# A change to a kernel

A Trainium2 kernel in raw Bass. Each change is traced through the code before it is run; then its result is given, and at the end why.

## The inputs

From the reference program:

~~~python
kernel_name = 'mk_prb_d2_jaxref_r8_4bf721'
~~~

The reference program's inputs, by name, type and shape:

~~~text
L0_attn_x: float32 [2, 1024, 512]
L0_attn_Wqkv: float32 [512, 384]
L0_attn_bqkv: float32 [384]
L0_attn_Wo: float32 [128, 512]
L0_attn_bo: float32 [512]
L0_ffn_W_res: float32 [16, 512]
L0_ffn_W_pre: float32 [4, 512]
L0_ffn_W_post: float32 [4, 512]
L0_ffn_H_res_base: float32 [4, 4]
L0_ffn_H_pre_base: float32 [4]
L0_ffn_H_post_base: float32 [4]
L0_ffn_gate: float32 [1]
L0_ffn_W_branch: float32 [128, 128]
L1_attn_Wq: float32 [4096, 512]
L1_attn_Wk_down: float32 [256, 512]
L1_attn_Wv_down: float32 [256, 512]
L1_attn_Wk_up: float32 [1024, 256]
L1_attn_Wv_up: float32 [1024, 256]
L1_attn_Wo: float32 [512, 4096]
L1_ffn_weight: float32 [512, 512]
L1_ffn_lora_A: float32 [8, 512, 16]
L1_ffn_lora_B: float32 [8, 16, 512]
L1_ffn_gw1: float32 [32, 512]
L1_ffn_gb1: float32 [32]
L1_ffn_ln_gamma: float32 [32]
L1_ffn_ln_beta: float32 [32]
L1_ffn_gw2: float32 [8, 32]
L1_ffn_gb2: float32 [8]
~~~

## The kernel

This version passes the check below. Parts that the changes do not touch are left out, as marked.

~~~python
from contextlib import ExitStack
import numpy as np
import concourse.bass as bass
from concourse import mybir
F32 = mybir.dt.float32
F32R = mybir.dt.float32r
BF16 = mybir.dt.bfloat16
ALU = mybir.AluOpType
ACT = mybir.ActivationFunctionType
AX = mybir.AxisListType
P = 128
B, S, HID = 2, 1024, 512
N = B * S
NT = N // P
TB = S // P
CH = HID // P
D = 128
LN_EPS = 1e-5
RMS_EPS = 1.1920929e-07
NS = 4
NZ = NS * NS
NLOG = NZ + 2 * NS
TAU = 0.1
SINKHORN_ITERS = 50
SINKHORN_CHUNK = 25
LATER_CHUNK = 20
PARTS, EARLY_HALVES = 2, 32
HEADS, KV_HEADS = 32, 8
REP = HEADS // KV_HEADS
# ... lines 30 to 33 left out
EXP, TOPK, RANK = 8, 2, 16
GH = 4 * EXP
# ... lines 36 to 40 left out
class Shared:
    def __init__(self, nc):
        self.nc, self.own, self.cleared = nc, [], []
    def semaphore(self, name):
        self.own.append(self.nc.alloc_semaphore(name))
        return self.own[-1]
    def end_stage(self):
        while self.cleared:
            self.nc.release_semaphore(self.cleared.pop())
# ... lines 50 to 53 left out
XT, WQ, WO, REST, SCALING, KEPT = 34, 66, 82, 98, 202, 204
def placed(nc, name, kb, shape, dt=F32):
    return nc.alloc_sbuf_tensor_at(name, shape, dt, offset=BASE + int(kb * 1024))
class Column:
    def __init__(self, nc, kb, end):
        self.nc, self.at, self.end = nc, kb, end
# ... lines 60 to 65 left out
def mm3(pe, out, terms, start=True, stop=True):
    n = len(terms)
    for i, (wh, wl, xh, xl) in enumerate(terms):
        pe.matmul(out, wh, xh, start=start and i == 0, stop=False)
        pe.matmul(out, wh, xl, start=False, stop=False)
        last = pe.matmul(out, wl, xh, start=False, stop=stop and i == n - 1)
    return last
def f32(ap):
    return ap.bitcast(F32)
# ... lines 75 to 78 left out
def turned_part(x):
    return x.rearrange("p t i j -> p t j i")
def part_of(x, k):
    return x[:, k * (TB // PARTS):(k + 1) * (TB // PARTS)]
def wide_rows(x):
    return x.unsqueeze(3).to_broadcast([P, x.shape[1], NS, NS])
def wide_cols(x):
    return x.unsqueeze(2).to_broadcast([P, x.shape[1], NS, NS])
def layer0_project(nc, a, m, bank):
    with ExitStack() as ctx:
        def sem(name):
            return m.semaphore(name)
        xT0_h, xT0_l = placed(nc, "xT0_h", XT, [P, CH, N], F32R), placed(nc, "xT0_l", WQ, [P, CH, N], F32R)
        wqkv = m.xn0[:, NT - 3:NT, :].rearrange("p t c -> p (t c)").rearrange("p (c f) -> p c f", c=CH)
        weights = Column(nc, 162, 178)
        wqkv2_h, wqkv2_l = weights("wqkv2_h", [P, CH, 3 * D], F32R), weights("wqkv2_l", [P, CH, 3 * D], F32R)
        wlog, lgT = weights("wlog", [P, CH, P]), weights("lgT0", [NLOG, 512])
        logs = Column(nc, 190, 194)
# ... lines 97 to 108 left out
        xn, x1 = m.xn0, m.acc
        Z, K, T = m.sk_z, m.sk_k, m.mix
# ... lines 111 to 119 left out
        head_done, k_ok = sem("a_head"), sem("a_k")
        scaled, summed, factor_ok = ([sem(f"a_{n}{i}") for i in range(PARTS)] for n in ("scaled", "summed", "factor"))
        TQ = 4
# ... lines 123 to 144 left out
        def _(pool):
            pool.memset(m.ident[:], 0.0).then_inc(const, 1)
# ... lines 147 to 168 left out
            def add_bo(t):
                pool.tensor_tensor(x1[:, t, :], x1[:, t, :], bo, ALU.add).then_inc(bo_ok, 1)
# ... lines 171 to 185 left out
            pool.wait_ge(k_ok, 1)
            for half in range(EARLY_HALVES):
                for k in range(PARTS):
                    factor = wide_rows(part_of(m.sk_row, k)) if half % 2 else wide_cols(part_of(m.sk_col, k))
                    pool.wait_ge(factor_ok[k], half + 1)
                    pool.tensor_tensor(part_of(T, k), part_of(K, k), factor, ALU.mult).then_inc(scaled[k], 1)
# ... lines 192 to 195 left out
        def _(dve):
            done = 0
            def after(ins):
                nonlocal done
                done += 1
                ins.then_inc(head_done, 1)
                dve.wait_ge(head_done, done)
            def stat(t):
                dve.bn_stats(st[:, t, :], x1[:, t, :]).then_inc(st_done, 1)
# ... lines 205 to 260 left out
            between = {0: [(stat, 12)], 1: [(stat, 13)], 2: [(low_xT, 8)], 3: [(stat, 14)], 4: [(low_xT, 9), (stat, 15)], 5: [(aggregate, 3)],
                       7: [(low_xT, 10)], 9: [(low_xT, 11)], 10: [(norm, 12)], 11: [(norm, 13)], 12: [(norm, 14)], 13: [(norm, 15)],
                       14: [(low_xT, 12)], 15: [(low_xT, 13)], 17: [(post, 2)], 18: [(low_xT, 14)], 20: [(low_xT, 15)], 29: [(post, 3)]}
            for half in range(EARLY_HALVES):
                for k in range(PARTS):
                    by = turned_part(part_of(T, k)) if half % 2 else part_of(T, k)
                    dve.wait_ge(scaled[k], half + 1)
                    dve.tensor_reduce(part_of(m.sk_sum, k), by, AX.X, ALU.add).then_inc(summed[k], 1)
                    dve.wait_ge(summed[k], half + 1)
                    dve.reciprocal(part_of(m.sk_col if half % 2 else m.sk_row, k), part_of(m.sk_sum, k)).then_inc(factor_ok[k], 1)
# ... lines 271 to 274 left out
        def _(act):
# ... lines 276 to 279 left out
            act.activation(wlogT_h[:], wlog[:], ACT.Copy).then_inc(wl_hi, 1)
            act.activation(wqkv2_h[:], wqkv, ACT.Copy).then_inc(wq_hi, 1)
            def high_xT(*tiles):
                for t in tiles:
                    act.wait_ge(xT_mm, t + 1)
                    act.activation(xT0_h[:, :, t * P:t * P + P], turn_bank(t)[:].rearrange("p (c t) -> p c t", c=CH),
                                   ACT.Copy).then_inc(xT_hi, 1)
            def take_lg(n):
# ... lines 288 to 290 left out
                act.activation(lgT[:], bank[5][0:NLOG, :], ACT.Copy).then_inc(lgT_ok, 1)
            def take_q(n):
# ... lines 293 to 295 left out
                act.activation(m.q0[:, 512 * n:512 * n + 512], bank[2][:], ACT.Identity, bias=bq[:, 0:1], scale=SCALE).then_inc(qk_ok, 1)
            def take_k(n):
                act.wait_ge(job_mm, 3 * n + 2)
                act.activation(m.k0[:, 512 * n:512 * n + 512], bank[3][:], ACT.Identity, bias=bqkv[:, 1:2]).then_inc(qk_ok, 1)
# ... lines 300 to 304 left out
            def take_v(n):
                act.wait_ge(v_mm, n + 1)
                act.activation(m.v0[:, TQ * n:TQ * n + TQ, :], bank[6][:].rearrange("p (t d) -> p t d", t=TQ),
                               ACT.Copy).then_inc(v_ok, 1)
# ... lines 309 to 313 left out
            act.activation(K[:], Z[:], ACT.Exp).then_inc(k_ok, 1)
            for k in range(PARTS):
                act.activation(part_of(m.sk_col, k), part_of(m.sk_lcol, k), ACT.Exp).then_inc(factor_ok[k], 1)
# ... lines 317 to 343 left out
        def _(pe):
            pe.wait_ge(const, 5)
            def turn_x(*tiles):
                for t in tiles:
# ... lines 348 to 350 left out
                    for c in range(CH):
                        last = pe.transpose(turn_bank(t)[:, c * P:(c + 1) * P], xn[:, t, c * P:(c + 1) * P], m.ident[:])
                    last.then_inc(xT_mm, 1)
            def product(bk, wh, wl, out, n):
                cols = slice(512 * n, 512 * n + 512)
                pe.wait_ge(xT_lo, TQ * (n + 1))
                return mm3(pe, bk, [(wh[:, c, out], wl[:, c, out], xT0_h[:, c, cols], xT0_l[:, c, cols]) for c in range(CH)])
            def logits(n):
# ... lines 359 to 362 left out
                product(bank[5][:], wlogT_h, wlogT_l, slice(0, P), n).then_inc(lgj_mm, 1)
            def job(n, k):
# ... lines 365 to 370 left out
                product(bank[2 + k][:], wqkv2_h, wqkv2_l, slice(k * D, k * D + D), n).then_inc(job_mm, 1)
            def turn_v(n):
# ... lines 373 to 375 left out
                for k in range(TQ):
                    last = pe.transpose(bank[6][:, k * D:k * D + D], vT[:, k * P:k * P + P], m.ident[:])
                last.then_inc(v_mm, 1)
            def turn_lg(n):
# ... lines 380 to 382 left out
                for k in range(TQ):
                    last = pe.transpose(log_place(n)[:, k * NLOG:(k + 1) * NLOG], lgT[:, k * P:k * P + P], m.ident[0:NLOG, 0:NLOG])
                last.then_inc(lg_mm, 1)
# ... lines 386 to 419 left out
def layer0_mix(nc, a, m, bank, bank2):
    with ExitStack() as ctx:
        def sem(name):
            return m.semaphore(name)
        sb = Column(nc, 196, SCALING)
        UQ = 4
        UNITS = NT // UQ
        Z, K = m.sk_z, m.sk_k
        T, rw, gate = m.mix, m.rw, m.gate
        sm, row, col, lrow, lcol = m.sk_sum, m.sk_row, m.sk_col, m.sk_lrow, m.sk_lcol
        rws, rwm = sb("rw_s", [P, NT, 2]), sb("rw_m", [P, NT, 2])
        probs = placed(nc, "probs0", XT, [P, 2, UQ, S])
        shares = placed(nc, "shares", WQ, [P, UQ, NS, D])
        y = placed(nc, "y", 154, [P, NT, D])
        PT_SLOTS = 3
        turned = Column(nc, 162, 178)
        pT, oT = turned("pT0", [P, PT_SLOTS, 512]), turned("oT0", [P, 512])
        wbr, wo0 = turned("wbr", [P, D]), turned("wo0", [P, HID])
        bo = sb("bo0", [1, HID])
        nmax, rsum, rinv = sb("nmax0", [P, NT]), sb("rsum0", [P, NT]), sb("rinv0", [P, NT])
        xn, x1 = m.xn0, m.acc
        w_in, gate_in, gate_ok, later = sem("b_w_in"), sem("b_gate_in"), sem("b_gate"), sem("b_later")
        chain, rw_exp = sem("b_chain"), sem("b_rwexp")
        scaled, summed, factor_ok = ([sem(f"b_{n}{i}") for i in range(PARTS)] for n in ("scaled", "summed", "factor"))
        k_ok, factors, logs_ok, z_ok, mix_ok = sem("b_k"), sem("b_factors"), sem("b_logs"), sem("b_z"), sem("b_mix")
        xp_ok, xp_mm, xpT_ok, y_mm, y_ok = (sem("b_" + n) for n in ("xp", "xpmm", "xpT", "ymm", "y"))
        s_mm, smax, p_exp, p_inv = (sem("b_" + n) for n in ("smm", "smax", "pexp", "pinv"))
# ... lines 447 to 457 stand in the diff
            sp.dma_start(gate[:, 0:1], a["gate"]).then_inc(gate_in, 16)
            sp.dma_start(wbr[:], a["w_branch"]).then_inc(w_in, 16)
            sp.dma_start(wo0[:], a["w_out0"]).then_inc(w_in, 16)
            sp.dma_start(bo[:], a["small0"][0:1, 3 + NLOG:SMALL0]).then_inc(w_in, 16)
            sp.wait_ge(m.copied, 16 * m.COPIES)
            for (_, low), src in zip(m.right[0], (m.gw1_s, m.la_s, m.lb_s, m.wf_s, m.dn_s)):
                sp.dma_start(f32(low[:]), src).then_inc(m.ffn_in, 16)
            sp.dma_start(m.xn_s, xn[:, TB:NT, :]).then_inc(later, 16)
            sp.wait_ge(y_ok, 4)
            sp.dma_start(m.y_s, y[:, TB:NT, :]).then_inc(later, 16)
# ... lines 468 to 483 stand in the diff
            def after(ins):
                nonlocal done
                done += 1
                ins.then_inc(chain, 1)
                dve.wait_ge(chain, done)
            pq = m.logits[:, :, NZ:NLOG].rearrange("p t (k n) -> p t k n", k=2)
            wide = lambda x: x[:].unsqueeze(3).to_broadcast([P, NT, 2, NS])
            def weights_max(_):
                after(dve.tensor_reduce(rwm[:], pq, AX.X, ALU.max))
                after(dve.tensor_tensor(rw[:], pq, wide(rwm), ALU.subtract))
                assert done == RW_MAX
            def weights(_):
                dve.wait_ge(rw_exp, 1)
                after(dve.tensor_reduce(rws[:], rw[:], AX.X, ALU.add))
                after(dve.reciprocal(rwm[:], rws[:]))
                after(dve.tensor_tensor(rw[:], rw[:], wide(rwm), ALU.mult))
                assert done == RW_DONE
            def gates(_):
                dve.wait_ge(gate_ok, 1)
                after(dve.tensor_scalar(gate[:, 1:2], gate[:, 1:2], 1.0, None, ALU.add))
                after(dve.reciprocal(gate[:, 2:3], gate[:, 1:2]))
                after(dve.tensor_scalar(gate[:, 3:4], gate[:, 2:3], -1.0, 1.0, ALU.mult, ALU.add))
                assert done == GATE
            def later_head(_):
                z = m.z1[:]
                after(dve.tensor_scalar(z, m.logits[:, TB:NT, 0:NZ].rearrange("p t (i j) -> p t i j", i=NS), 1.0 / TAU, None, ALU.mult))
                after(dve.tensor_reduce(m.sm1[:], z, AX.X, ALU.max))
                after(dve.tensor_tensor(z, z, wide_rows(m.sm1[:]), ALU.subtract))
                after(dve.tensor_reduce(m.lcol1[:], turned_part(z), AX.X, ALU.max))
                after(dve.tensor_tensor(z, z, wide_cols(m.lcol1[:]), ALU.subtract))
                assert done == LATER_HEAD
            def maximum(t):
                dve.wait_ge(s_mm, t + 1)
                dve.tensor_reduce(nmax[:, t:t + 1], bank2[2 + 2 * (t % 2)], AX.X, ALU.max, negate=True).then_inc(smax, 1)
            def invert(t):
                dve.wait_ge(p_exp, t + 1)
                dve.reciprocal(rinv[:, t:t + 1], rsum[:, t:t + 1]).then_inc(p_inv, 1)
# ... lines 521 to 558 stand in the diff
            mix = ours.rearrange("p t i j -> p t (i j)")
# ... lines 560 to 566 stand in the diff
                    for t in tiles:
                        if j == NS:
                            dve.wait_ge(y_ok, t // 4 + 1)
                        dve.wait_ge(*ready[t])
                        for i in range(NS):
                            into = x1[:, t, i * D:i * D + D]
                            dve.scalar_tensor_tensor(out=into, in0=xn[:, t, j * D:(j + 1) * D] if j < NS else y[:, t, :],
                                                     scalar=T[:, t, i, j:j + 1] if j < NS else rw[:, t, 1, i:i + 1], in1=into,
                                                     op0=ALU.mult, op1=ALU.add).then_inc(mixed, 1)
                        mixes += NS
                        ready[t] = mixed, mixes
                        for step, unit_tile in between.pop(at, ()):
# ... lines 579 to 613 stand in the diff
                        if qt == 0:
                            take_y(unit - 1)
                        for j in TURNS[qt]:
                            n = TB * (unit - 1) + j
                            act.wait_ge(t_mm, n + 1)
# ... lines 619 to 660 stand in the diff
                pe.wait_ge(xp_ok, UQ * NS * (n + 1))
                if n:
                    pe.wait_ge(t_ok, TB * n)
                for k in range(UQ):
                    for j in range(NS):
                        last = pe.matmul(bank[0][:, k * P:(k + 1) * P], shares[:, k, j, :], m.ident[:], start=j == 0, stop=j == NS - 1)
                last.then_inc(xp_mm, 1)
            def branch(n):
                pe.wait_ge(xpT_ok, n + 1)
# ... lines 670 to 686 stand in the diff
                            if n >= 2:
                                pe.wait_ge(t_ok, n - 1)
                            for k in range(UQ):
                                ins = pe.transpose(bank[n % 2][:, k * P:(k + 1) * P], probs[:, (unit - 1) % 2, k, j * P:(j + 1) * P], m.ident[:])
                            ins.then_inc(t_mm, 1)
                        if qt == 0:
                            if unit == 1:
                                pe.wait_ge(w_in, 48)
                            branch(unit - 1)
                            pe.wait_ge(p_exp, UQ * unit)
                            turn(0)
                            pe.wait_ge(y_ok, unit)
                            turn(1)
                        for j in WEIGHS[qt]:
                            n = TB * (unit - 1) + j
                            pe.wait_ge(t_ok, n + 1)
                            if j == 0 and unit > 1:
                                pe.wait_ge(x1_ok, UQ * (unit - 1))
                            pe.matmul(bank[6][:], m.v0[:, bp * TB + j, :], pT[:, n % PT_SLOTS, :], start=j == 0,
# ... lines 706 to 720 stand in the diff
                    e = (NS + 1) * n + j
# ... lines 722 to 728 stand in the diff
        def sem(name):
            return m.semaphore(f"c{b}_{name}")
        def at(name, kb, shape, dt=F32):
            return placed(nc, f"{name}{b}", kb, shape, dt)
        first, final = b == 0, b == B - 1
        TQ, HALVES = 4, 2
        x1 = m.acc[:, TB * b:TB * b + TB, :]
        xT_h, xT_l = m.xT[b][:, 0], m.xT[b][:, 1]
        RIGHT = m.right[b]
        (gw1_h, gw1_l), (la_h, la_l), (lb_h, lb_l), (wf_h, wf_l), (dn_h, dn_l) = RIGHT
        up_h, up_l = at("up_h", 98, [P, 2, LC, KVW], F32R), at("up_l", 114, [P, 2, LC, KVW], F32R)
        cmp_h, cmp_l = at("cmp_h", 130, [P, 2 * LC, S], F32R), at("cmp_l", 146, [P, 2 * LC, S], F32R)
        SLOTS = 4
        xn, st_kv = at("xn1", 162, [P, TB, HID]), at("kv_out", 162, [P, SLOTS, 2, 512], F32R)
        tmpT = at("tmpT", 190, [P, S])
        tmpT_first = at("tmpT_first", 178, [P, S])
        dn_parts = tuple(x[:].rearrange("p c (g k e) -> p c g k e", g=KV_HEADS, k=2) for x in (dn_h, dn_l))
        col = Column(nc, 194, KEPT)
        sb = lambda name, shape, dt=F32: col(f"{name}{b}", shape, dt)
# ... lines 748 to 755 left out
        gates, score, rev = sb("gates", [P, TB, EXP]), sb("score", [P, TB, EXP]), sb("rev", [P, TB, EXP])
# ... lines 757 to 765 left out
        st_done, mv_done, var_eps, rstd_ok, xn_ok = sem("st"), sem("mv"), sem("var"), sem("rstd"), sem("xn")
# ... lines 767 to 769 left out
        chain, hvar, hrstd, diff, ediff, cnt_mm = (sem(n) for n in ("chain", "hvar", "hrstd", "diff", "ediff", "cnt"))
# ... lines 771 to 784 left out
        def _(sp):
            sp.dma_start(small[:], a["small1"]).then_inc(w_in, 16)
            if first:
# ... lines 788 to 791 left out
                for k, (high, low) in enumerate(RIGHT):
                    sp.dma_start(m.parts[k][:, 0], f32(high[:])).then_inc(parts_out, 16)
                    sp.dma_start(m.parts[k][:, 1], f32(low[:])).then_inc(parts_out, 16)
                sp.wait_ge(w_lo, 16)
                for k, up in enumerate((up_h, up_l)):
                    sp.dma_start(m.up_parts[:, k], f32(up[:])).then_inc(parts_out, 16)
            else:
                for k in (3, 0, 1, 4, 2):
                    for j, part in enumerate(RIGHT[k]):
                        sp.dma_start(f32(part[:]), m.parts[k][:, j]).then_inc(p_in[k], 16)
                for k, up in enumerate((up_h, up_l)):
                    sp.dma_start(f32(up[:]), m.up_parts[:, k]).then_inc(p_in[5], 16)
            for w, (kind, i, n) in enumerate(ups):
# ... lines 805 to 817 left out
                if w == 2:
                    if first:
                        sp.wait_ge(lr_ok, HALVES)
                        sp.dma_start(m.tmp_s, tmpT[:]).then_inc(spilled, 16)
                    else:
                        sp.dma_start(tmpT_first[:], m.tmp_s).then_inc(tmp_in, 16)
            for i in range(SLOTS):
                sp.wait_ge(stored[i], 16 * len(range(i, len(ups), SLOTS)))
            if first:
                sp.wait_ge(parts_out, 16 * 12)
                sp.wait_ge(spilled, 16)
        @block.gpsimd
        def _(pool):
            pool.memset(mhalf[:], -0.5).then_inc(const, 1)
            for e in range(EXP):
                pool.memset(rev[:, :, e:e + 1], float(EXP - e)).then_inc(const, 1)
            pool.wait_ge(const, 1 + EXP)
            def split_low(high, low):
# ... lines 836 to 842 stand in the diff
                pool.wait_ge(mv_done, TQ * (n + 1))
                pool.tensor_scalar(veps[:, cols], mv[:, cols, 1], 1.0, LN_EPS, ALU.mult, ALU.add).then_inc(var_eps, 1)
                pool.wait_ge(var_eps, n + 1)
                pool.tensor_tensor(rstd[:, cols], veps[:, cols], mhalf[:, cols], ALU.pow).then_inc(rstd_ok, 1)
            if first:
                for high, low in ((gw1_h, gw1_l), (la_h, la_l), (dn_h, dn_l), (lb_h, lb_l)):
                    split_low(high[:], low[:])
                for kv in range(2):
                    pool.wait_ge(p_in[kv], 16)
                    for c in range(LC):
                        for k in range(2):
                            ks = slice(512 * k, 512 * k + 512)
                            pool.tensor_tensor(up_h[:, kv, c, ks], f32(up_l[:, kv, c, ks]), m.zero[:].to_broadcast([P, 512]), ALU.add).then_inc(w_hi, 1)
                            pool.wait_ge(w_hi, 4 * kv + 2 * c + k + 1)
                            pool.tensor_tensor(up_l[:, kv, c, ks], f32(up_l[:, kv, c, ks]), f32(up_h[:, kv, c, ks]), ALU.subtract).then_inc(w_lo, 1)
                pool.wait_ge(bo_in, 16)
                for t in range(TB, NT):
# ... lines 860 to 865 left out
        def latent_parts(d, bk):
            pr, n = downs[d]
            for half in range(2):
                for odd in range(2):
                    rows = slice(odd * 64, odd * 64 + 64)
                    cols = slice((2 * pr + half) * P + n * 64, (2 * pr + half) * P + n * 64 + 64)
# ... lines 872 to 874 left out
        def _(dve):
            def stats(n):
                for t in range(TQ * n, TQ * n + TQ):
                    dve.bn_stats(stat[:, t, :], x1[:, t, :]).then_inc(st_done, 1)
# ... lines 879 to 881 left out
            def norm(t):
                dve.wait_ge(rstd_ok, t // TQ + 1)
                dve.wait_ge(mv_done, t // TQ * TQ + TQ)
                dve.tensor_scalar(xn[:, t, :], x1[:, t, :], mv[:, t, 0:1], rstd[:, t:t + 1], ALU.subtract,
                                  ALU.mult).then_inc(xn_ok, 1)
            def low_xT(t):
                dve.wait_ge(xT_hi, t + 1)
                cols = slice(t * P, t * P + P)
                dve.tensor_tensor(xT_l[:, :, cols], bank[t % 2][:].rearrange("p (c t) -> p c t", c=CH),
                                  f32(xT_h[:, :, cols]), ALU.subtract).then_inc(xT_lo, 1)
            def add_main(t):
                dve.wait_ge(main_mm, t + 1)
                dve.wait_ge(xn_ok, t + 1)
                dve.tensor_tensor(x1[:, t, :], x1[:, t, :], bank[MAIN_BANKS[t % 2]][:], ALU.add).then_inc(main_ok, 1)
# ... lines 896 to 898 left out
            def low_latent(d):
                dve.wait_ge(dn_hi, d + 1)
                for high, low, src in latent_parts(d, bank[DOWN_BANKS[d % 3]]):
                    last = dve.tensor_tensor(low, src, f32(high), ALU.subtract)
                last.then_inc(dn_ok, 1)
# ... lines 904 to 908 left out
            def after(ins):
                nonlocal steps
                steps += 1
                ins.then_inc(chain, 1)
                dve.wait_ge(chain, steps)
# ... lines 914 to 916 left out
            def gating():
                dve.wait_ge(h_ok, HALVES)
                after(dve.tensor_reduce(hstat[:, 0, :], h[:], AX.X, ALU.add))
# ... lines 920 to 924 left out
                after(dve.tensor_reduce(hstat[:, 1, :], hs[:], AX.X, ALU.add))
# ... lines 926 to 936 left out
                for e in range(EXP):
                    yield
                    after(dve.tensor_tensor(hs[:], h[:], gw2[:, e, :].unsqueeze(1).to_broadcast([P, TB, GH]), ALU.mult))
                    after(dve.tensor_reduce(gates[:, :, e], hs[:], AX.X, ALU.add))
                yield
                after(dve.tensor_tensor(gates[:], gates[:], gb2.unsqueeze(1).to_broadcast([P, TB, EXP]), ALU.add))
                for k in range(TOPK):
                    after(dve.tensor_reduce(top[:, k, :], gates[:], AX.X, ALU.max))
                    after(dve.tensor_tensor(score[:], gates[:], bc(top[:, k, :]), ALU.is_ge))
                    yield
                    after(dve.tensor_tensor(score[:], score[:], rev[:], ALU.mult))
                    after(dve.tensor_reduce(best[:], score[:], AX.X, ALU.max))
                    yield
                    after(dve.tensor_tensor(pick[:, :, k, :], score[:], bc(best[:]), ALU.is_equal))
                    if k + 1 < TOPK:
                        after(dve.scalar_tensor_tensor(out=gates[:], in0=pick[:, :, k, :], scalar=-1e38, in1=gates[:],
# ... lines 953 to 995 left out
            if final:
# ... lines 997 to 1003 left out
                for n in range(2 * HALVES):
# ... lines 1005 to 1011 left out
                    if n == 2:
                        dve.wait_ge(lr_ok, HALVES)
# ... lines 1014 to 1025 left out
        def _(act):
            def high_xT(t):
                act.wait_ge(xT_mm, t + 1)
                act.activation(xT_h[:, :, t * P:t * P + P], bank[t % 2][:].rearrange("p (c t) -> p c t", c=CH),
                               ACT.Copy).then_inc(xT_hi, 1)
            def hidden(n):
# ... lines 1032 to 1036 left out
                act.activation(tmpT[:, 512 * n:512 * n + 512], bank[3][:], ACT.Copy).then_inc(lr_ok, 1)
            def high_latent(d):
                act.wait_ge(dn_mm, d + 1)
                for high, _, src in latent_parts(d, bank[DOWN_BANKS[d % 3]]):
                    last = act.activation(high, src, ACT.Copy)
                last.then_inc(dn_hi, 1)
# ... lines 1043 to 1053 left out
            for w in range(len(ups)):
# ... lines 1055 to 1058 left out
                act.activation(st_kv[:, slot, 0, :], bank[UP_BANKS[w % 6]], ACT.Copy).then_inc(kv_hi, 1)
                if w == GATE_EXP:
                    act.wait_ge(diff, 1)
                    act.activation(tg[:, 1, :], best[:], ACT.Exp).then_inc(ediff, 1)
            if final:
                for n in range(2 * HALVES):
# ... lines 1065 to 1067 left out
                    act.activation(m.tw_h[:], m.tw[:], ACT.Copy).then_inc(tw_hi, 1)
        @block.tensor
        def _(pe):
            def turn_x(t):
# ... lines 1072 to 1074 left out
                for c in range(CH):
                    last = pe.transpose(bank[t % 2][:, c * P:(c + 1) * P], xn[:, t, c * P:(c + 1) * P], m.ident[:])
                last.then_inc(xT_mm, 1)
# ... lines 1078 to 1100 left out
            def turn_h(n):
# ... lines 1102 to 1104 left out
                for k in range(TQ):
                    last = pe.transpose(bank[7][:, k * GH:(k + 1) * GH], hT[:, k * P:(k + 1) * P], m.ident[0:GH, 0:GH])
                last.then_inc(ht_mm, 1)
# ... lines 1108 to 1119 left out
            def up(w):
                kind, i, n = ups[w]
                if w == 0:
                    pe.wait_ge(dn_ok, len(downs))
                    pe.wait_ge(lr_ok, HALVES)
                    pe.wait_ge(h_ok, HALVES)
# ... lines 1126 to 1129 left out
                if kind == "k":
                    if first and i == 0 and n in (0, 4):
                        pe.wait_ge(w_lo, 11 + n // 4)
                    ks, ts = slice(n * D, n * D + D), slice(i * 512, i * 512 + 512)
# ... lines 1134 to 1161 left out
            if final:
                pe.wait_ge(diff, 2)
                pe.matmul(bank[4][:, 0:TOPK * EXP], m.ones[:], m.counts[:, 0], start=True, stop=True).then_inc(cnt_mm, 1)
                for n in range(2 * HALVES):
# ... lines 1166 to 1170 left out
                    for k in range(TQ):
                        last = pe.transpose(bank[0][:, k * P:(k + 1) * P], m.wexp[:, k, :, :].rearrange("p e r -> p (e r)"), m.ident[:])
                    last.then_inc(wx_mm, 1)
# ... lines 1174 to 1176 left out
                    for t in range(TQ * n, TQ * n + TQ):
# ... lines 1178 to 1181 left out
                        mm3(pe, bank[MAIN_BANKS[t % 2]][:], [(m.tw_h[:, ts], m.tw_l[:, ts], lb_h[:], lb_l[:])]).then_inc(lora_mm, 1)
def layer1_attention(nc, a, m, bank, bank2, out, b):
    with ExitStack() as ctx:
        def sem(name):
            return m.semaphore(f"{name}{b}")
# ... lines 1187 to 1198 left out
        PT_SLOTS = 3
        pT = sb("pT", [P, PT_SLOTS, 2, REP * P], F32R)
        oT = sb("oT", [P, 2, 2, REP * P], F32R)
        free = sb("free", [P, 4])
        nmax, rsum, rinv = (sb(n, [P, TB, REP]) for n in ("nmax", "rsum", "rinv"))
# ... lines 1204 to 1206 left out
        s_mm, s_max, p_exp, p_inv, p_ok, p_last = (sem("e_" + n) for n in ("s_mm", "s_max", "p_exp", "p_inv", "p_ok", "p_last"))
# ... lines 1208 to 1211 left out
        if mixes_later:
            later_x, later_y, product = sb("later_x", [P, HID]), sb("later_y", [P, D]), sb("product", [P, NS, D])
            later_in, mixed = sem("e_later_in"), sem("e_mixed")
            scaled, summed, factor_ok = sem("e_scaled"), sem("e_summed"), sem("e_factor")
            logs_ok, z_ok, k_ok, share, share_ok = (sem("e_" + n) for n in ("logs", "z", "k", "share", "share_ok"))
# ... lines 1217 to 1228 left out
            def factors(half):
# ... lines 1230 to 1251 left out
        def steps(last):
# ... lines 1253 to 1270 left out
            def scores(u, h, behind=2, then=2, maximum=0):
                emit("scores", u, h)
                if maximum:
                    later(maximum, "max", u, h)
                else:
                    order.append(("max", u, h))
                later(maximum + behind, "probs", u, h)
                later(maximum + behind + then, "norm", u, h)
# ... lines 1279 to 1352 left out
        def _(sp):
# ... lines 1354 to 1364 left out
            def loads(it, g, mixed_now=()):
# ... lines 1366 to 1374 left out
                sp.wait_ge(s_mm, it * SC + SC)
# ... lines 1376 to 1403 left out
        def _(pool):
# ... lines 1405 to 1412 left out
            def mixing(t):
                x = m.acc[:, TB * (b + 1) + t, :].rearrange("p (i c) -> p i c", i=NS)
                pool.wait_ge(later_in, 32 * (t + 1))
                for j in range(NS + 1):
# ... lines 1417 to 1421 left out
                    pool.tensor_tensor(product[:], stream.unsqueeze(1).to_broadcast([P, NS, D]),
                                       weight.unsqueeze(2).to_broadcast([P, NS, D]), ALU.mult).then_inc(mixed, 1)
                    pool.wait_ge(mixed, n + 1)
                    pool.tensor_tensor(x, x, product[:], ALU.add).then_inc(mixed, 1)
                    yield
            def body(it, last, beside=iter(())):
                for kind, *arg in steps(last):
# ... lines 1429 to 1434 left out
                    if kind == "norm" and arg[1] < REP - 1:
# ... lines 1436 to 1438 left out
                        pool.tensor_tensor(p, p, rinv[:, u, h:h + 1].to_broadcast([P, (TB - u) * P]), ALU.mult).then_inc(p_ok, 1)
# ... lines 1440 to 1446 left out
                    if mixes_later and it == recentred and (kind, *arg) == ("heads", 0):
                        pool.wait_ge(k_ok, 1)
# ... lines 1449 to 1451 left out
            def scaling(half):
                pool.wait_ge(factor_ok, factors(half))
                pool.tensor_tensor(T1, m.k1[:], over_rows(m.row1) if half % 2 else over_cols(m.col1), ALU.mult).then_inc(scaled, 1)
# ... lines 1455 to 1469 left out
        def _(dve):
# ... lines 1471 to 1475 left out
            def factor(half):
                dve.wait_ge(scaled, half + 1)
                by = T1 if half % 2 == 0 else T1.rearrange("p t i j -> p t j i")
                dve.tensor_reduce(m.sm1[:], by, AX.X, ALU.add).then_inc(summed, 1)
                dve.wait_ge(summed, half + 1)
                dve.reciprocal((m.col1 if half % 2 else m.row1)[:], m.sm1[:]).then_inc(factor_ok, 1)
            def recentre():
                dve.wait_ge(logs_ok, 2)
                dve.tensor_tensor(m.z1[:], m.z1[:], over_rows(m.lrow1), ALU.add).then_inc(z_ok, 1)
                dve.wait_ge(z_ok, 1)
                dve.tensor_tensor(m.z1[:], m.z1[:], over_cols(m.lcol1), ALU.add).then_inc(z_ok, 1)
                dve.memset(m.col1[:], 1.0).then_inc(factor_ok, 1)
            def finish():
                mix = T1.rearrange("p t i j -> p t (i j)")
                dve.wait_ge(factor_ok, factors(halves))
                dve.tensor_tensor(T1, m.k1[:], over_rows(m.row1), ALU.mult).then_inc(share, 1)
                dve.wait_ge(share, 1)
                dve.tensor_tensor(T1, T1, over_cols(m.col1), ALU.mult).then_inc(share, 1)
                dve.wait_ge(share, 2)
                dve.tensor_scalar(mix, mix, m.gate[:, 2:3], None, ALU.mult).then_inc(share, 1)
                dve.wait_ge(share, 3)
                dve.tensor_scalar(mix[:, :, 0:NZ:NS + 1], mix[:, :, 0:NZ:NS + 1], m.gate[:, 3:4], None, ALU.add).then_inc(share_ok, 1)
            def body(it, last):
                for kind, *arg in steps(last):
# ... lines 1500 to 1506 left out
                    if kind == "max":
                        h = arg[1]
                        off, n, _ = columns(u)
                        dve.wait_ge(s_mm, it * SC + (REP * u + h + 1))
                        dve.sem_inc(s_seen, 1)
                        row = bank2[2 * (h % 2)][:, off:off + n]
# ... lines 1513 to 1588 left out
        def _(pe):
# ... lines 1590 to 1594 left out
            def body(it, last):
                for kind, *arg in steps(last):
                    u = arg[0]
                    if kind == "scores":
# ... lines 1599 to 1610 left out
                        qs = slice(i * P, i * P + P)
# ... lines 1612 to 1669 left out
def program(nc, a, out):
    with ExitStack() as ctx:
        psum = ctx.enter_context(nc.psum_tensor("psum", [P, 8 * 512], F32))
        bank = [psum[:, 512 * i:512 * i + 512] for i in range(8)]
# ... lines 1674 to 1677 left out
        m.ident, m.ones, m.zero = consts("ident", [P, P]), consts("ones", [P, P]), consts("zero", [P, 1])
# ... lines 1679 to 1686 left out
        m.mix, m.rw = kept("mix", [P, NT, NS, NS]), kept("rw", [P, NT, 2, NS])
# ... lines 1688 to 1703 left out
        m.ffn_in, m.ffn_hi, m.copied = (ctx.enter_context(nc.semaphore(n)) for n in ("ffn_in", "ffn_hi", "copied"))
# ... lines 1705 to 1707 left out
        m.q0, m.k0, m.v0 = placed(nc, "q0", 130, [P, N]), placed(nc, "k0", 138, [P, N]), placed(nc, "v0", 146, [P, NT, D])
        m.logits = placed(nc, "logits", 194, [P, NT, NLOG])
        m.xT, m.wq, m.wo, m.right = [], [], [], []
# ... lines 1711 to 1778 left out
~~~

## The check

Each version is built for the chip and then run in the instruction-level simulator with its race detector on. The run must end, and the outputs must be finite and agree with the reference within bounds. A version can fail by a data race, a semaphore race, a deadlock, NaN or inf, wrong values, a read of memory that it has not written, or a refusal by the build. The simulator fills memory that was never written with NaN and refuses most reads of bytes that still belong to an earlier tile.

## Change 1, to the kernel above

~~~diff
--- before.py
+++ after.py
@@ -447,11 +447,13 @@
         t_mm, t_ok, pv_mm = (sem("b_" + n) for n in ("tmm", "t", "pv"))
         o_ok, wo_mm, x1_ok, mixed = (sem("b_" + n) for n in ("o", "womm", "x1", "mixed"))
         part_ok, part_mm, added = sem("b_part"), sem("b_partmm"), sem("b_added")
-        RW_MAX, RW_DONE, GATE, LATER_HEAD = 2, 5, 8, 13
+        RW_MAX, RW_DONE, GATE, LATER_HEAD = 2, 6, 9, 14
         TURNS, WEIGHS = ((0, 1, 2), (3, 4), (5, 6), (7,)), ((0,), (1, 2), (3, 4), (5, 6, 7))
-        FIRST_MAX, PER_UNIT = 3, 17
-        BY_ACT, SHARE_SLOTS = range(TB - 3, TB), UQ
-        CHUNKS = (SINKHORN_ITERS - SINKHORN_CHUNK - EARLY_HALVES // 2, SINKHORN_CHUNK)
+        FIRST_MAX, PER_UNIT, HALVES = 7, 20, 2 * SINKHORN_ITERS - EARLY_HALVES
+        BY_ACT, SHARE_SLOTS = range(TB - 3, TB), 8
+        slots = placed(nc, "slots", XT, [P, SHARE_SLOTS, NS, D])
+        def out_bank(t):
+            return bank[(7, 6, 0, 1)[t % UQ] if t >= NT - UQ else 7 - t % 2][:]
         block = ctx.enter_context(nc.Block())
         @block.sync
         def _(sp):
@@ -468,16 +470,13 @@
             sp.wait_ge(later, 32)
         @block.gpsimd
         def _(pool):
-            for part, count in enumerate(CHUNKS):
-                if part:
-                    pool.wait_ge(k_ok, 1)
-                have = 2 * CHUNKS[0] * part + part + 1
-                with pool.Fori(0, count) as it:
-                    for half in range(2):
-                        for k in range(PARTS):
-                            factor = wide_rows(part_of(row, k)) if half else wide_cols(part_of(col, k))
-                            pool.wait_ge(factor_ok[k], it * 2 + (have + half))
-                            pool.tensor_tensor(part_of(T, k), part_of(K, k), factor, ALU.mult).then_inc(scaled[k], 1)
+            pool.wait_ge(k_ok, 1)
+            with pool.Fori(0, HALVES // 2) as it:
+                for half in range(2):
+                    for k in range(PARTS):
+                        factor = wide_rows(part_of(row, k)) if half else wide_cols(part_of(col, k))
+                        pool.wait_ge(factor_ok[k], it * 2 + (1 + half))
+                        pool.tensor_tensor(part_of(T, k), part_of(K, k), factor, ALU.mult).then_inc(scaled[k], 1)
         @block.vector
         def _(dve):
             done = 0
@@ -521,38 +520,35 @@
             def add_heads(t):
                 dve.wait_ge(wo_mm, t + 1)
                 dve.wait_ge(p_inv, t + 1)
-                dve.scalar_tensor_tensor(out=x1[:, t, :], in0=bank[7 - t % 2][:], scalar=rinv[:, t:t + 1], in1=x1[:, t, :],
+                dve.scalar_tensor_tensor(out=x1[:, t, :], in0=out_bank(t), scalar=rinv[:, t:t + 1], in1=x1[:, t, :],
                                          op0=ALU.mult, op1=ALU.add).then_inc(x1_ok, 1)
-            between = {0: [(weights_max, 0)], 2: [(weights, 0)], 5: [(gates, 0)], 9: [(later_head, 0)]}
-            for t in range(NT):
-                at = FIRST_MAX + PER_UNIT * (t // UQ)
-                k = t % UQ
-                between.setdefault(at + 4 * k, []).append((maximum, t))
-                between.setdefault(at + 4 * k + 3, []).append((invert, t))
-                between.setdefault(at + PER_UNIT + (14 if t // UQ < UNITS - 1 else 5) + k, []).append((add_heads, t))
+            between = {0: [(weights, 0)], 1: [(maximum, 2)], 3: [(maximum, 3)], 4: [(gates, 0)], 5: [(later_head, 0)],
+                       6: [(invert, t) for t in range(UQ)]}
+            for t in range(UQ, NT):
+                at = FIRST_MAX + PER_UNIT * (t // UQ - 1) + 5 * (t % UQ)
+                between.setdefault(at, []).append((maximum, t))
+                between.setdefault(min(at + 7, HALVES - 1), []).append((invert, t))
+            for t in range(NT - UQ):
+                between.setdefault(FIRST_MAX + PER_UNIT * (t // UQ + 1) + (1, 1, 3, 4)[t % UQ], []).append((add_heads, t))
+            weights_max(0)
+            dve.wait_ge(logs_ok, 2)
+            after(dve.tensor_tensor(Z[:], Z[:], wide_rows(lrow[:]), ALU.add))
+            dve.tensor_tensor(Z[:], Z[:], wide_cols(lcol[:]), ALU.add).then_inc(z_ok, 1)
             for k in range(PARTS):
-                dve.sem_inc(factor_ok[k], 1)
-            for part, count in enumerate(CHUNKS):
-                before = 2 * CHUNKS[0] * part
-                if part:
-                    dve.wait_ge(logs_ok, 2)
-                    after(dve.tensor_tensor(Z[:], Z[:], wide_rows(lrow[:]), ALU.add))
-                    dve.tensor_tensor(Z[:], Z[:], wide_cols(lcol[:]), ALU.add).then_inc(z_ok, 1)
-                    for k in range(PARTS):
-                        dve.memset(part_of(col, k), 1.0).then_inc(factor_ok[k], 1)
-                for half in range(before, before + 2 * count):
-                    for k in range(PARTS):
-                        by = turned_part(part_of(T, k)) if half % 2 else part_of(T, k)
-                        dve.wait_ge(scaled[k], half + 1)
-                        dve.tensor_reduce(part_of(sm, k), by, AX.X, ALU.add).then_inc(summed[k], 1)
-                        dve.wait_ge(summed[k], half + 1)
-                        dve.reciprocal(part_of(col if half % 2 else row, k), part_of(sm, k)).then_inc(factor_ok[k], 1)
-                    for step, t in between.pop(half, ()):
-                        step(t)
+                dve.memset(part_of(col, k), 1.0).then_inc(factor_ok[k], 1)
+            maximum(0)
+            maximum(1)
+            for half in range(HALVES):
                 for k in range(PARTS):
-                    dve.wait_ge(factor_ok[k], before + part + 1 + 2 * count)
-                if part == 0:
-                    dve.sem_inc(factors, 1)
+                    by = turned_part(part_of(T, k)) if half % 2 else part_of(T, k)
+                    dve.wait_ge(scaled[k], half + 1)
+                    dve.tensor_reduce(part_of(sm, k), by, AX.X, ALU.add).then_inc(summed[k], 1)
+                    dve.wait_ge(summed[k], half + 1)
+                    dve.reciprocal(part_of(col if half % 2 else row, k), part_of(sm, k)).then_inc(factor_ok[k], 1)
+                for step, t in between.pop(half, ()):
+                    step(t)
+            for k in range(PARTS):
+                dve.wait_ge(factor_ok[k], 1 + HALVES)
             ours = T[:, 0:TB]
             after(dve.tensor_tensor(ours, K[:], wide_rows(row[:]), ALU.mult))
             after(dve.tensor_tensor(ours, ours, wide_cols(col[:]), ALU.mult))
@@ -560,7 +556,7 @@
             after(dve.tensor_scalar(mix, mix, gate[:, 2:3], None, ALU.mult))
             dve.tensor_scalar(mix[:, :, 0:NZ:NS + 1], mix[:, :, 0:NZ:NS + 1], gate[:, 3:4], None, ALU.add).then_inc(mix_ok, 1)
             dve.wait_ge(mix_ok, 1)
-            mixes, at = 0, 2 * sum(CHUNKS)
+            mixes, at = 0, HALVES
             ready = {t: (x1_ok, t + 1) for t in range(TB)}
             for tiles in ((0, 1), (2, 3, 4)):
                 for j in range(NS + 1):
@@ -579,35 +575,48 @@
                             step(unit_tile)
                         at += 1
             assert not between, (at, between)
+            for t in range(NT - UQ, NT):
+                add_heads(t)
             for n, t in enumerate(BY_ACT):
                 dve.wait_ge(part_mm, (NS + 1) * (n + 1))
                 dve.wait_ge(x1_ok, t + 1)
                 dve.tensor_tensor(x1[:, t, :], x1[:, t, :], bank[2 + n][:], ALU.add).then_inc(added, 1)
         @block.scalar
         def _(act):
+            act.activation(lrow[:], row[:], ACT.Ln).then_inc(logs_ok, 1)
+            act.activation(lcol[:], col[:], ACT.Ln).then_inc(logs_ok, 1)
+            act.wait_ge(z_ok, 1)
+            act.activation(K[:], Z[:], ACT.Exp).then_inc(k_ok, 1)
+            act.wait_ge(chain, RW_MAX)
+            act.activation(rw[:], rw[:], ACT.Exp).then_inc(rw_exp, 1)
             act.wait_ge(gate_in, 16)
             act.activation(gate[:, 1:2], gate[:, 0:1], ACT.Exp, scale=-1.0).then_inc(gate_ok, 1)
-            act.wait_ge(chain, RW_MAX)
-            act.activation(rw[:], rw[:], ACT.Exp).then_inc(rw_exp, 1)
-            def share(n):
-                act.wait_ge(chain, RW_DONE)
-                for k in range(UQ):
-                    t = UQ * n + k
-                    for j in range(NS):
-                        act.activation(shares[:, k, j, :], xn[:, t, j * D:(j + 1) * D], ACT.Copy,
-                                       scale=rw[:, t, 0, j:j + 1]).then_inc(xp_ok, 1)
+            def share(t):
+                if t == 0:
+                    act.wait_ge(chain, RW_DONE)
+                if t >= UQ:
+                    act.wait_ge(xp_mm, t // UQ)
+                for j in range(NS):
+                    act.activation(shares[:, t % UQ, j, :], xn[:, t, j * D:(j + 1) * D], ACT.Copy,
+                                   scale=rw[:, t, 0, j:j + 1]).then_inc(xp_ok, 1)
             def turn_xp(n):
                 act.wait_ge(xp_mm, n + 1)
                 act.activation(y[:, UQ * n:UQ * n + UQ, :].rearrange("p t d -> p (t d)"), bank[0][:], ACT.Copy).then_inc(xpT_ok, 1)
             def take_y(n):
                 act.wait_ge(y_mm, n + 1)
                 act.activation(y[:, UQ * n:UQ * n + UQ, :].rearrange("p t d -> p (t d)"), bank[1][:], ACT.Copy).then_inc(y_ok, 1)
-            def logs():
-                act.wait_ge(factors, 1)
-                act.activation(lrow[:], row[:], ACT.Ln).then_inc(logs_ok, 1)
-                act.activation(lcol[:], col[:], ACT.Ln).then_inc(logs_ok, 1)
-                act.wait_ge(z_ok, 1)
-                act.activation(K[:], Z[:], ACT.Exp).then_inc(k_ok, 1)
+            def product(e):
+                t, j = BY_ACT[e // (NS + 1)], e % (NS + 1)
+                if e == 0:
+                    act.wait_ge(mix_ok, 1)
+                if e >= SHARE_SLOTS:
+                    act.wait_ge(part_mm, e - SHARE_SLOTS + 1)
+                for i in range(NS):
+                    act.activation(slots[:, e % SHARE_SLOTS, i, :], xn[:, t, j * D:(j + 1) * D] if j < NS else y[:, t, :], ACT.Copy,
+                                   scale=T[:, t, i, j:j + 1] if j < NS else rw[:, t, 1, i:i + 1]).then_inc(part_ok, 1)
+            (gw_h, gw_l), (la_h, la_l), (lb_h, lb_l), (wf_h, wf_l), (dn_h, dn_l) = m.right[0]
+            def weight_high(high, low):
+                act.activation(high, f32(low), ACT.Copy).then_inc(m.ffn_hi, 1)
             for unit in range(UNITS + 1):
                 for qt in range(UQ):
                     if unit:
@@ -619,42 +628,34 @@
                             if n >= PT_SLOTS:
                                 act.wait_ge(pv_mm, n - PT_SLOTS + 1)
                             act.activation(pT[:, n % PT_SLOTS, :], bank[n % 2][:], ACT.Copy).then_inc(t_ok, 1)
+                            if unit == UNITS and j % 2:
+                                product(j // 2)
                     if unit < UNITS:
                         t = UQ * unit + qt
                         act.wait_ge(smax, t + 1)
                         act.activation(probs[:, unit % 2, qt, :], bank2[2 + 2 * (t % 2)], ACT.Exp, bias=nmax[:, t:t + 1],
                                        accum_out=rsum[:, t:t + 1]).then_inc(p_exp, 1)
-                        if t == 1:
-                            share(0)
-                        if t == 2:
+                        share(t)
+                        if t == UQ:
                             act.wait_ge(chain, LATER_HEAD)
                             act.activation(m.k1[:], m.z1[:], ACT.Exp)
                             act.activation(m.col1[:], m.lcol1[:], ACT.Exp)
+                        if unit == 2:
+                            if qt == 0:
+                                act.wait_ge(m.ffn_in, 16 * 5)
+                            weight_high(wf_h[:, qt, :], wf_l[:, qt, :])
+                            if qt:
+                                high, low = m.right[0][qt - 1]
+                                weight_high(high[:], low[:])
                 if unit:
                     act.wait_ge(pv_mm, TB * unit)
                     act.activation(oT[:], bank[6][:], ACT.Copy).then_inc(o_ok, 1)
-                if 0 < unit < UNITS:
-                    share(unit)
-                if unit == 0:
-                    logs()
                 if unit < UNITS:
                     turn_xp(unit)
-                if unit == 2:
-                    act.wait_ge(m.ffn_in, 16 * 5)
-                    for high, low in m.right[0][:-1]:
-                        act.activation(high[:], f32(low[:]), ACT.Copy).then_inc(m.ffn_hi, 1)
-            act.wait_ge(mix_ok, 1)
-            for n, t in enumerate(BY_ACT):
-                for j in range(NS + 1):
-                    e = (NS + 1) * n + j
-                    if e >= SHARE_SLOTS:
-                        act.wait_ge(part_mm, e - SHARE_SLOTS + 1)
-                    for i in range(NS):
-                        act.activation(shares[:, e % SHARE_SLOTS, i, :], xn[:, t, j * D:(j + 1) * D] if j < NS else y[:, t, :], ACT.Copy,
-                                       scale=T[:, t, i, j:j + 1] if j < NS else rw[:, t, 1, i:i + 1]).then_inc(part_ok, 1)
-            act.wait_ge(part_mm, (NS + 1) * len(BY_ACT))
-            high, low = m.right[0][-1]
-            act.activation(high[:], f32(low[:]), ACT.Copy).then_inc(m.ffn_hi, 1)
+            for e in range(TB // 2, (NS + 1) * len(BY_ACT)):
+                product(e)
+                if e == SHARE_SLOTS:
+                    weight_high(dn_h[:], dn_l[:])
         @block.tensor
         def _(pe):
             def branch_in(n):
@@ -670,17 +671,24 @@
                 for k in range(UQ):
                     last = pe.matmul(bank[1][:, k * P:(k + 1) * P], y[:, UQ * n + k, :], wbr[:], start=True, stop=True)
                 last.then_inc(y_mm, 1)
+            def scores(t):
+                if t >= 2:
+                    pe.wait_ge(p_exp, t - 1)
+                for half in range(2):
+                    ks = slice(t // TB * S + 512 * half, t // TB * S + 512 * half + 512)
+                    last = pe.matmul(bank[2 + 2 * (t % 2) + half][:], m.q0[:, t * P:t * P + P], m.k0[:, ks], start=True, stop=True)
+                last.then_inc(s_mm, 1)
+            def head_out(t):
+                if t % UQ >= 2 and t < NT - UQ:
+                    pe.wait_ge(x1_ok, t - 1)
+                qs = slice(t % UQ * P, t % UQ * P + P)
+                pe.matmul(out_bank(t), oT[:, qs], wo0[:], start=True, stop=True).then_inc(wo_mm, 1)
             for unit in range(UNITS + 1):
-                b, bp = unit * UQ // TB, (unit - 1) * UQ // TB
+                bp = (unit - 1) * UQ // TB
                 for qt in range(UQ):
                     if unit < UNITS:
-                        t = UQ * unit + qt
-                        if t >= 2:
-                            pe.wait_ge(p_exp, t - 1)
-                        for half in range(2):
-                            ks = slice(b * S + 512 * half, b * S + 512 * half + 512)
-                            last = pe.matmul(bank[2 + 2 * (t % 2) + half][:], m.q0[:, t * P:t * P + P], m.k0[:, ks], start=True, stop=True)
-                        last.then_inc(s_mm, 1)
+                        if qt or not unit:
+                            scores(UQ * unit + qt)
                     if unit:
                         def turn(j):
                             n = TB * (unit - 1) + j
@@ -706,15 +714,17 @@
                                       stop=j == TB - 1).then_inc(pv_mm, 1)
                             if j + 2 < TB:
                                 turn(j + 2)
+                if unit + 1 < UNITS:
+                    scores(UQ * unit + UQ)
                 if unit:
                     pe.wait_ge(o_ok, unit)
-                    for t in range(UQ * unit - UQ, UQ * unit):
-                        if t >= 2:
-                            pe.wait_ge(x1_ok, t - 1)
-                        qs = slice(t % UQ * P, t % UQ * P + P)
-                        pe.matmul(bank[7 - t % 2][:], oT[:, qs], wo0[:], start=True, stop=True).then_inc(wo_mm, 1)
+                    head_out(UQ * unit - UQ)
+                    head_out(UQ * unit - UQ + 1)
                 if unit < UNITS:
                     branch_in(unit)
+                if unit:
+                    head_out(UQ * unit - UQ + 2)
+                    head_out(UQ * unit - UQ + 3)
             pe.wait_ge(p_exp, NT)
             for n, t in enumerate(BY_ACT):
                 for j in range(NS + 1):
@@ -722,7 +732,7 @@
                     pe.wait_ge(part_ok, NS * (e + 1))
                     if j == 0:
                         pe.matmul(bank[2 + n][:], m.ones[0:1, :], bo[:], start=True, stop=False)
-                    pe.matmul(bank[2 + n][:], m.ident[:], shares[:, e % SHARE_SLOTS, :, :].rearrange("p i d -> p (i d)"), start=False,
+                    pe.matmul(bank[2 + n][:], m.ident[:], slots[:, e % SHARE_SLOTS, :, :].rearrange("p i d -> p (i d)"), start=False,
                               stop=j == NS).then_inc(part_mm, 1)
 def layer1_inputs(nc, a, m, bank, b):
     with ExitStack() as ctx:
@@ -836,7 +846,7 @@
                 pool.tensor_tensor(low, f32(low), f32(high), ALU.subtract).then_inc(w_lo, 1)
             for n in range(HALVES):
                 if first:
-                    pool.wait_ge(m.ffn_hi, 5)
+                    pool.wait_ge(m.ffn_hi, TB)
                     for c in (2 * n, 2 * n + 1):
                         split_low(wf_h[:, c], wf_l[:, c])
                 cols = slice(TQ * n, TQ * n + TQ)
~~~

### Trace

1. Hunks in order.
- Constants: `RW_DONE, GATE, LATER_HEAD` become 6, 9, 14. `HALVES` is 100 − 32 = 68. `SHARE_SLOTS` is 8. New buffer `slots` sits at XT. New `out_bank`.
- Pool: one loop of 34 trips behind `k_ok`; the first chunk goes.
- DVE: recentring comes first, then a new `between` table; four `add_heads` come after the mixing loop.
- Act: logs first, `share` per tile, `product` partly inside unit 4, `weight_high` in eight pieces.
- PE: `scores` one tile ahead, `head_out` split around `branch_in`, part matmuls read `slots`.
- layer1_inputs: Pool waits for `ffn_hi` at `TB` instead of 5.

2. Do the `chain` counts match? `weights_max` makes 2, the Z `after` makes 3, `weights` (half 0) 6, `gates` (half 4) 9, `later_head` (half 5) 14. All the asserts hold, and Act's waits for 2, 6 and 14 name those same steps.

3. Recentring. Act writes lrow and lcol from row and col, which the previous block left, giving `logs_ok` 2. DVE waits for 2, adds lrow, waits through `after`, adds lcol with `z_ok`. Act waits for `z_ok`, writes K, `k_ok`; Pool waits for `k_ok`. Can `memset(part_of(col, k), 1.0)` overtake the Ln that reads col? It stands after `dve.wait_ge(logs_ok, 2)`, so no. Row is next written at half 0, which needs Pool and hence `k_ok`. Algebraically 16 + 34 iterations remain 50, and folding the factors into Z leaves the sequence unchanged.

4. Sinkhorn counts. The memset gives `factor_ok` 1; Pool trip 0 waits 1 then 2; a middle trip, it=17, waits 35 and 36; trip 33 waits 67 and 68. DVE half h waits `scaled` h+1 and posts `factor_ok` h+2. The end value is 69, which is `1 + HALVES`. T is overwritten only after the reciprocal behind its reduce, so the loop is ordered.

5. The `between` table. Maxima: 0 and 1 before the loop, 2 at half 1, 3 at half 3, then 4..15 at 7, 12, 17, 22, 27, 32, 37, 42, 47, 52, 57, 62. Inverts: 0..3 at 6, then 14, 19, ... 64, and 15 at min(69, 67) = 67. Heads: 0..3 at 28, 28, 30, 31; 4..7 at 48, 48, 50, 51; 8..11 at 68, 68, 70, 71. The mixing loop has 10 + 15 trips, so `at` covers 68..92 and everything is popped. Tile order is ascending in each kind, as the counting semaphores require.

6. Does unit 0 deadlock? PE does scores 0 and 1, then scores 2 waits `p_exp` 1. Act's first exp needs `smax` 1, posted before half 0. Act's `share(0)` needs `chain` 6 from `weights` at half 0, which needs `rw_exp`; Act posts that before its loop. Pool and K also precede it. `gate_ok` is posted there too. Scores 4 waits `p_exp` 3, then `branch_in(0)` waits `xp_ok` 16, met after `share(3)`; Act's `turn_xp(0)` follows. No cycle.

7. Unit 1 to 2. Maximum 8 at half 27 needs `s_mm` 9: `scores(8)` is issued before PE's `o_ok` wait and needs `p_exp` 7, with `smax` 7 posted at half 17. Heads 0 and 1 at half 28 need `wo_mm` 2 behind `o_ok` 1; Act posts that after `pv_mm` 8. `head_out(2)` waits `x1_ok` 1 after `branch_in(1)`, whose `xp_ok` 32 was met by `share(7)`. Heads 2 and 3 at 30 and 31 raise `x1_ok` to 4, which PE's unit 2 j=0 wants. Maximum 9 at half 32 needs scores 9, which PE reaches after that point. So half 31 precedes half 32 as needed.

8. Last units. Maximum 12 at 47 precedes heads 4, 5 at 48; heads 6, 7 at 50, 51 release unit 3 (`x1_ok` 8); maximum 13 comes at 52. Invert 15 at half 67 needs `p_exp` 16 from Act unit 3, free of PE unit 4. PE unit 4 wants `x1_ok` 12, posted at `at` = 71 in mixing. Mixing at 68..71 needs only `x1_ok` 1 and 2 plus heads 8..11 (`head_out(10)` waits `x1_ok` 9, from at 68). Act's `product(0)` in unit 4 waits `mix_ok`, posted before mixing. Heads 12..15 follow mixing and need PE's unit 4 end, which waits nothing further from DVE. It terminates.

9. PSUM banks. Could `head_out(12)` on bank 7 meet head 10's read? PE has waited `x1_ok` 12. Bank 6 for tile 13 follows `o_ok` 4. Banks 0 and 1 for tiles 14 and 15: the last transposes were n = 30 and 31, and PE waited `t_ok` 32 for j = 7. In earlier units tile 4 takes bank 7 after `x1_ok` 4; tiles 2 and 3 wait `x1_ok` 1 and 2. `branch_in` on bank 0 keeps its `t_ok` TB·n wait. Part groups in banks 2, 3, 4 follow `p_exp` 16. The Trainium skill's PSUM page says two engines on one bank and quadrant at once raise an error; each handover here has a semaphore.

10. `slots` is 8·4·128·4 = 16384 bytes at 34..50 KiB, exactly `probs[:, 0]`. Who last reads those bytes? Unit 4 transposes `probs[:, (4 − 1) % 2]`, slot 1, at 50..66. Slot 0 (unit 2's tiles) was read in PE unit 3, and Act passed `pv_mm` 24 at the end of unit 3. The TensorE page says matmuls finish in program order, so those transposes are done. Reuse within `slots`: e ≥ 8 waits `part_mm` e − 7, and PE reads after `part_ok` 4(e+1).

11. `shares`: `share(4)` waits `xp_mm` 1, `share(8)` 2, `share(12)` 3, each covering all four slots. Slot index t % 4 matches `branch_in`'s k.

12. oT is rewritten after `pv_mm` 8·unit, and PE's earlier head matmuls precede those. Probs for unit u reuse a slot read in PE unit u−1, covered by `pv_mm` 8(u−1).

13. `weight_high`: 4 pieces of wf, 3 of gw1, la, lb, 1 of dn at e == 8: total 8 = `TB`. `split_low` already indexes wf by c in 0..3, so the slices exist. `ffn_in` 80 is waited first. Does the earlier dn write hit live data? Its placement is left out. The old wait for all `part_mm` would guard `shares` (66..74), whose last reader `branch_in(3)` is behind Act's `xp_mm` 4. In layer1_inputs dn lives beside xT, so overlap with `slots` is unlikely but not printed. The other highs were already written while `probs` and `shares` were live.

14. Forecast: no fault found. The riskiest new access is `slots` over `probs[:, 0]`, closed by `act.wait_ge(pv_mm, TB * unit)` at unit 3. What remains open is the unseen placement of the right-hand weights and other `ffn_hi` waits in left-out lines. A pass is expected.

Verdict before the run: it passes the check (chance of passing: 86 in 100).

### Result

The version passed the check. It also gave the right result on a Trainium2 chip.

## Why change 1 passed

A near version deadlocked:

~~~text
DeadlockException: Deadlock detected!
simulate(): machine quiescent with 43 timeline(s) still parked — deadlock:
  core 0 I-1244: parked on SemWait { wait: SyncWait { sync_type: semaphore, id: 171, ant_name: Some("b_y"), wait_mode: sem_ge_imm, wait_value: Some(4), wait_reg: None }, receive_overhead_ns: 0 }
  core 0 I-1265: parked on SemWait { wait: SyncWait { sync_type: semaphore, id: 160, ant_name: Some("b_factor0"), wait_mode: sem_ge_reg, wait_value: None, wait_reg: Some("Pool_tmp_1262") }, receive_overhead_ns: 35 }
[cut]
~~~

From that version to this one:

~~~diff
--- before.py
+++ after.py
@@ -528,7 +528,7 @@
                 at = FIRST_MAX + PER_UNIT * (t // UQ - 1) + 5 * (t % UQ)
                 between.setdefault(at, []).append((maximum, t))
-                between.setdefault(at + 4, []).append((invert, t))
+                between.setdefault(min(at + 7, HALVES - 1), []).append((invert, t))
             for t in range(NT - UQ):
-                between.setdefault(FIRST_MAX + PER_UNIT * (t // UQ + 1) + (1, 2, 4, 5)[t % UQ], []).append((add_heads, t))
+                between.setdefault(FIRST_MAX + PER_UNIT * (t // UQ + 1) + (1, 1, 3, 4)[t % UQ], []).append((add_heads, t))
             weights_max(0)
             dve.wait_ge(logs_ok, 2)
~~~

The schedule could most easily have broken in unit 2. Before PV matmul j=0, PE obeys `pe.wait_ge(x1_ok, UQ * (unit - 1))`, so it waits for 4. The transpose for j=2 and `scores(9)` both stand behind that wait on PE. Act's exp of tile 8 follows the `TURNS[0]` waits, up to `t_mm` 11, so it needs that transpose.

DVE must therefore run `add_heads` for tiles 0 to 3 before `invert(8)` (`p_exp` 9) and `maximum(9)` (`s_mm` 10). Here the heads stand at halves 28, 28, 30 and 31, `maximum(9)` at 32 and `invert(8)` at 27 + 7 = 34.

The near version put the heads at 28, 29, 31 and 32, and `invert(8)` at 31. That list was filled before the heads, so `invert(8)` stood ahead of head 2 and closed a cycle. `maximum(9)` likewise stood ahead of head 3 at 32, so either old line alone would still close a cycle (not run).

The message shows a wait for `b_y` >= 4, which fits SP's `sp.wait_ge(y_ok, 4)`, and Pool at `b_factor0`. Both are likely downstream of the stopped DVE, whose own wait is cut. The deciding rule is each queue's program order against its waits, from the code.

The trace in hindsight. Step 7 decided it: it placed heads 2 and 3 at 30 and 31, ahead of `maximum(9)` at 32, and tied them to PE's `x1_ok` 4. It omitted the other half, `invert(8)` at 34, which needs the same release; step 5 gives its time only inside "14, 19, ... 64". Step 14 named the `slots` reuse as the riskiest place, whereas the near run broke on the DVE schedule. Step 13 rested on left-out lines for the placement of dn; the passing run settles that doubt and the other `ffn_hi` waits for the check, and the reported chip result was right as well.

To carry over. When steps are interleaved into another engine's loop by a table of times, check for each step that waits on PE or Act whether they first need a later step of the same table, counting list order within one slot.
